# A change to a kernel

A Trainium2 kernel in raw Bass. Each change is traced through the code before it is run; then its result is given, and at the end why.

## The inputs

From the reference program:

~~~python
kernel_name = 'mk_conv_seq_d2_conv_nchw512_r4_c5bf84'
~~~

The reference program's inputs, by name, type and shape:

~~~text
x: float32 [8, 128, 32, 32]
L0_conv_ln1_g: float32 [128]
L0_conv_ln1_b: float32 [128]
L0_conv_in_w: float32 [384, 128]
L0_conv_in_b: float32 [384]
L0_conv_out_w: float32 [128, 128]
L0_conv_out_b: float32 [128]
L0_conv_ln2_g: float32 [128]
L0_conv_ln2_b: float32 [128]
L0_conv_fc1_w: float32 [256, 128]
L0_conv_fc1_b: float32 [256]
L0_conv_fc2_w: float32 [128, 256]
L0_conv_fc2_b: float32 [128]
L1_conv_wq: float32 [64, 128]
L1_conv_bq: float32 [64]
L1_conv_wk: float32 [64, 128]
L1_conv_bk: float32 [64]
L1_conv_wv: float32 [64, 128]
L1_conv_bv: float32 [64]
L1_conv_wo: float32 [128, 64]
L1_conv_bo: float32 [128]
~~~

## The kernel

This version passes the check below. Parts that the changes do not touch are left out, as marked.

~~~python
from contextlib import ExitStack
import concourse.bass as bass
from concourse import mybir
F32 = mybir.dt.float32
F32R = mybir.dt.float32r
BF16 = mybir.dt.bfloat16
ACT = mybir.ActivationFunctionType
ALU = mybir.AluOpType
AXIS_X = mybir.AxisListType.X
IMAGES, C, SIDE = 8, 128, 32
WIN = 8
KEYS = WIN * WIN
TOKENS = SIDE * SIDE
HALF = TOKENS // 2
WH = HALF // KEYS
PAIRS = WH // 2
HEADS, DH = 8, 16
QUADS = 4
HIDDEN = 256
E = 64
# ... lines 21 to 23 left out
Q_, K_, O_, F1_, F2_ = 0, 1, 2, 3, 5
class Loop:
    def __init__(self, eng, i):
        self.eng, self.i, self.kept = eng, i, {}
    def number(self, a, b):
        if isinstance(self.i, int):
            return a * self.i + b
        if (a, b) not in self.kept:
            self.kept[a, b] = self.eng.snap(self.i * a + b)
        return self.kept[a, b]
    def half(self, c):
        return Half(self, c)
# ... lines 36 to 38 left out
    def image(self, c, times=1):
        return self.number(times, times * (c + 1))
    def follows(self, c):
        return not isinstance(self.i, int) or self.i + c >= 0
class Half:
# ... lines 44 to 61 stand in the diff
    ctx = ExitStack()
    with ctx:
        def sb(name, shape, dt=F32):
            return ctx.enter_context(nc.sbuf_tensor(name, shape, dt))
        def sem(name):
            return ctx.enter_context(nc.semaphore(name))
        def sems(name, n):
            return [sem(f"{name}{k}") for k in range(n)]
# ... lines 70 to 77 left out
        G1, B1, G2, B2, INB, OUTB, FC1B, FC2B, BO, BQ = 0, 1, 2, 3, 4, 7, 8, 10, 11, 12
        kv_bias = sb("kv_bias", [128, 2 * E])
        wT = sb("wT", [128, 10, C])
        w_full = sb("w_full", [128, 7, C])
        wh = sb("wh", [128, 7, C], F32R)
        wl = sb("wl", [128, 7, C], F32R)
        wv_cols = sb("wv_cols", [128, C])
# ... lines 85 to 87 left out
        head_a = sb("head_a", [128, 2])
        ident = sb("ident", [128, 128])
# ... lines 90 to 95 stand in the diff
        mv1 = sb("mv1", [128, 4, 2])
        rstd1 = sb("rstd1", [128, 4])
        xn_tok = sb("xn_tok", [128, 4, C])
        xn = sb("xn", [C, HALF])
        xn_h = sb("xn_h", [C, HALF], F32R)
        xn_l = sb("xn_l", [C, HALF], F32R)
        q_h = sb("q_h", [C, HALF], F32R)
        q_l = sb("q_l", [C, HALF], F32R)
        k_h = sb("k_h", [C, HALF], F32R)
        k_l = sb("k_l", [C, HALF], F32R)
        v_tok = sb("v_tok", [128, PAIRS, C])
        qd_h = sb("qd_h", [C, 2, QUADS, HALF], F32R)
        qd_l = sb("qd_l", [C, 2, QUADS, HALF], F32R)
        kd_h = sb("kd_h", [C, 2, WH, 2, KEYS], F32R)
        kd_l = sb("kd_l", [C, 2, WH, 2, KEYS], F32R)
# ... lines 111 to 141 left out
        p_score = bank("p_score")
        p_scoreT = bank("p_scoreT")
        p_attn = bank("p_attn")
# ... lines 145 to 156 stand in the diff
        xnT_ready, xn_high, xn_low, xn_full = sem("xnT_ready"), sem("xn_high"), sem("xn_low"), sem("xn_full")
        q_ready, q_high, q_low, k_ready, k_high, k_low = (
# ... lines 159 to 164 stand in the diff
        attn_ready, inv_ready, o_tok_ready = sems("attn_ready", 4), sems("inv_ready", 4), sems("o_tok_ready", 4)
        oT_ready, o_high, o_low, proj_ready, y1_ready = (
            sem("oT_ready"), sem("o_high"), sem("o_low"), sem("proj_ready"), sem("y1_ready"))
        yT_ready, ln2_stats, ln2_mv, ln2_var, ln2_rstd, yn_tok_set = (
            sem("yT_ready"), sem("ln2_stats"), sem("ln2_mv"), sem("ln2_var"), sem("ln2_rstd"), sem("yn_tok_set"))
        ynT_ready, yn_high, yn_low = sem("ynT_ready"), sem("yn_high"), sem("yn_low")
        fc1_ready, hid_high, hid_full, hid_low = sems("fc1_ready", 2), sems("hid_high", 2), sems("hid_full", 2), sems("hid_low", 2)
        fc2_ready, y2_ready, y2_high, y2_low = sem("fc2_ready"), sem("y2_ready"), sem("y2_high"), sem("y2_low")
        kv_ready, kv_kept = sem("kv_ready"), sem("kv_kept")
        kvT_ready, kvT_kept, bT_ready, bT_kept = sem("kvT_ready"), sem("kvT_kept"), sem("bT_ready"), sem("bT_kept")
        mT_ready, mT_kept, m_high, m_low, d_kept = sem("mT_ready"), sem("mT_kept"), sem("m_high"), sem("m_low"), sem("d_kept")
        fin_ready, fin_kept = sems("fin_ready", 2), sems("fin_kept", 2)
# ... lines 177 to 183 stand in the diff
            return half.rearrange("p (v win row c) -> p v win row c", v=2, win=4, row=WIN)[:, v]
        def in_rows(half, v):
# ... lines 186 to 191 stand in the diff
            step_even(first, more=True, c=False)
            step_odd(first, more=True, d=False)
# ... lines 194 to 202 left out
        def _(sp):
            def load(dst, src, done=w_dma):
                sp.dma_start(dst, src).then_inc(done, 16)
            def column(v, n=1):
                return v.rearrange("(n p) -> p n", n=n)
# ... lines 208 to 218 stand in the diff
            with nc.allow_non_contiguous_dma(reason="biases and gains, one element per partition"):
                load(col(B1), column(ln1_b), qkv_w_dma)
# ... lines 221 to 227 left out
            load(kv_rows[E:2 * E, :], wv)
            load(wo_rows[:, 0:E], wo)
# ... lines 230 to 241 stand in the diff
                    sp.wait_ge(scoreT_ready[PAIRS - 1], h.n(2))
                for j in range(QUADS):
                    head_pair = slice(32 * j, 32 * j + 32)
                    sp.dma_start(qd_h[head_pair, h.par, j, :].bitcast(F32), q_h[head_pair, :].bitcast(F32)
                                 ).then_inc(q_high_dma, 16)
                sp.wait_ge(q_low, h.n())
                for j in range(QUADS):
                    head_pair = slice(32 * j, 32 * j + 32)
                    sp.dma_start(qd_l[head_pair, h.par, j, :].bitcast(F32), q_l[head_pair, :].bitcast(F32)
                                 ).then_inc(q_low_dma, 16)
            def spread_v(h):
                sp.wait_ge(v_kept, h.n())
                if h.follows(2):
                    sp.wait_ge(attn_ready[PAIRS - 1], h.n(2))
                slot = vd[:, h.par].rearrange("row (p win) a d j -> row p win a (d j)", win=2)
                for a in range(2):
                    for win in range(2):
                        sp.dma_start(slot[64 * a:64 * a + 64, :, win, a, 0:KEYS],
                                     v_tok[64 * win:64 * win + 64, :, 64 * a:64 * a + 64]).then_inc(v_dma, 16)
            def store(loop, c):
                for half in range(2):
                    dst = out.rearrange("b c (h row) win -> b h c (row win)", h=2)[loop.number(1, c), half]
# ... lines 264 to 276 stand in the diff
            def step_odd(loop, more, d):
                if more:
# ... lines 279 to 283 left out
            def epilogue(loop):
                store(loop, 0)
                for half in range(2):
                    sp.wait_ge(out_dma[half], 16 * IMAGES)
            images(sp, prologue, step_even, step_odd, epilogue)
        @block.gpsimd
        def _(pool):
            pool.memset(ident[:], 0.0).then_inc(ident_set, 1)
# ... lines 292 to 295 left out
            pool.tensor_scalar(neg_ident[:], ident[:], -1.0, None, ALU.mult).then_inc(const_ready, 1)
# ... lines 297 to 315 stand in the diff
                pool.wait_ge(mv_set, h.n())
# ... lines 317 to 323 left out
            def k_low_block(h):
                if h.follows(2):
                    pool.wait_ge(scoreT_ready[PAIRS - 1], h.n(2))
                pool.wait_ge(k_low, h.n())
                waited()
                pool.tensor_scalar(kd_l[:, h.par, :, 0, :], k_l[:].bitcast(F32).rearrange("p (win k) -> p win k", k=KEYS),
                                   head_a[:, 0:1], None, ALU.mult).then_inc(kd_low[0], 1)
# ... lines 331 to 341 left out
            def rstd1_of(h):
# ... lines 343 to 367 stand in the diff
                    rstd2_of(Part(loop, 0))
                if with_c:
# ... lines 370 to 382 left out
        def _(pe):
            def three_passes(dst, blocks, moving):
# ... lines 385 to 387 left out
                    last = pe.matmul(dst, weight, moving_part, start=k == 0, stop=k == len(passes) - 1)
# ... lines 389 to 405 stand in the diff
                    pe.transpose(p_c[k // 4][:, C * (k % 4):C * (k % 4) + C], weight, ident[:])
                pe.transpose(p_c[1][:, 2 * C:3 * C], wo_rows[:], ident[:]).then_inc(wT_ready, 1)
            def load_biases():
                pe.wait_ge(wT_kept, 2)
                pe.wait_ge(bias_kept, 1)
                for k in range(2):
# ... lines 412 to 438 stand in the diff
                pe.wait_ge(q_low, h.n())
                for p in range(PAIRS):
                    last = pe.matmul(p_a[0][:, C * p:C * p + C], xn[:, C * p:C * p + C], wv_cols[:],
                                     start=True, stop=True)
# ... lines 443 to 449 stand in the diff
                        pe.wait_ge(max_ready[PAIRS - 1], h.n(1))
                else:
                    pe.wait_ge(max_ready[p - 1], h.n())
                for j in range(QUADS):
                    for win, rows in ((1, 2 * KEYS), (0, KEYS)):
                        last = pe.matmul(p_score[0:rows, 2 * KEYS * j:2 * KEYS * (j + 1)],
                                         qd_h[:, h.par, j, 2 * KEYS * p:2 * KEYS * p + rows],
                                         kd_h[:, h.par, 2 * p + win], start=True, stop=True)
# ... lines 458 to 467 stand in the diff
                        pe.wait_ge(probs_ready[PAIRS - 1], h.n(1))
# ... lines 469 to 554 left out
            def d_bT(loop, c):
                pe.wait_ge(kvT_kept, loop.image(c))
                pe.sem_inc(pe_waits, 1)
# ... lines 558 to 563 stand in the diff
                if half == 0:
# ... lines 565 to 572 left out
            def prologue(loop):
# ... lines 574 to 592 stand in the diff
                    c_transpose(c)
# ... lines 594 to 600 stand in the diff
                if with_tail:
                    c_fc2(tail)
                b_attn(b, 0)
                if with_c:
# ... lines 605 to 611 stand in the diff
                b_score(b, 3)
# ... lines 613 to 618 left out
                    d_bT(loop, -1)
# ... lines 620 to 625 stand in the diff
                    c_back(c)
# ... lines 627 to 634 left out
                if with_c:
                    c_fc1(c, 0)
# ... lines 637 to 642 stand in the diff
            def step_odd(loop, more, d):
                step(loop, loop.half(1), more, more, True, d, d, not more)
            def epilogue(loop):
# ... lines 646 to 667 left out
                pe.wait_ge(v_kept, 2 * IMAGES)
# ... lines 669 to 671 left out
        def _(act):
            def load_exp_table(h):
                if h.follows(1):
                    act.wait_ge(exp_table, h.n(1))
                act.activation(table_sink[:, 0:1], ident[:, 0:1], ACT.Exp).then_inc(exp_table, 1)
            def load_silu_table(h):
# ... lines 678 to 683 stand in the diff
                    act.wait_ge(q_ready, h.n(1))
                if h.follows(1):
                    act.wait_ge(v_ready, h.n(1))
                for dst, done in ((xn_h, xn_high), (xn, xn_full)):
                    for v in range(2):
                        last = act.activation(in_windows(dst[:], v), in_rows(p_a[1][:], v), ACT.Copy)
                    last.then_inc(done, 1)
# ... lines 691 to 697 stand in the diff
                if h.follows(1):
                    act.wait_ge(kd_high[0], h.n(1))
                if h.follows(1):
                    act.wait_ge(kd_high[1], h.n(1))
                act.activation(k_h[:], p_a[1][:], ACT.Identity, bias=qkv_b[:, 1:2]).then_inc(k_high, 1)
            def a_k_block(h, a):
                if h.follows(2):
                    act.wait_ge(scoreT_ready[PAIRS - 1], h.n(2))
                act.wait_ge(k_high, h.n())
                act.activation(kd_h[:, h.par, :, a, :], k_h[:].bitcast(F32).rearrange("p (win k) -> p win k", k=KEYS),
                               ACT.Copy, scale=head_a[:, a:a + 1]).then_inc(kd_high[a], 1)
# ... lines 709 to 752 left out
            def d_out(loop, c, half):
                act.wait_ge(fin_ready[half], loop.image(c))
                if loop.follows(c - 1):
                    act.wait_ge(out_dma[half], loop.image(c - 1, times=16))
# ... lines 757 to 760 left out
            def prologue(loop):
# ... lines 762 to 768 stand in the diff
                a_k(a)
# ... lines 770 to 792 stand in the diff
                    c_o(Part(loop, 0))
# ... lines 794 to 824 left out
            images(act, prologue, step_even, step_odd, epilogue)
# ... lines 826 to 853 stand in the diff
            def head_columns():
                dve.wait_ge(ident_set, 2)
                heads = ident[:].rearrange("p (j a d) -> p a j d", j=QUADS, a=2)
# ... lines 857 to 872 stand in the diff
                    last = dve.bn_stats(stats[:, t, :], src[:, C * t:C * t + C])
                last.then_inc(stats_set, 1)
# ... lines 875 to 882 left out
            def normalise(h, dst, src, mv, rstd, rstd_set, done, read):
                dve.wait_ge(rstd_set, h.n())
                if h.follows(1):
                    dve.wait_ge(read, h.n(1))
                for t in h.tiles:
                    last = dve.tensor_scalar(dst[:, t, :], src[:, C * t:C * t + C], mv[:, t, 0:1], rstd[:, t:t + 1],
# ... lines 889 to 911 stand in the diff
                dve.wait_ge(k_high, h.n())
                if h.follows(1):
                    dve.wait_ge(kd_low[0], h.n(1))
                if h.follows(1):
# ... lines 916 to 927 stand in the diff
                    if h.follows(1):
# ... lines 929 to 1014 left out
            def d_out_last(loop):
                dve.wait_ge(fin_ready[1], loop.image(0))
                dve.wait_ge(out_dma[1], loop.image(-1, times=16))
                for v in range(2):
                    last = dve.tensor_scalar(in_rows(out_sb[:, 1, :], v), in_windows(p_a[0][:], v), d_col[:, 0:1],
# ... lines 1020 to 1046 stand in the diff
                b_widen(b, 1)
# ... lines 1048 to 1065 stand in the diff
                    d_kvT(loop, -1)
                if with_c:
# ... lines 1068 to 1087 left out
                if with_last:
# ... lines 1089 to 1094 stand in the diff
            def step_odd(loop, more, d):
# ... lines 1096 to 1138 left out
~~~

## The check

Each version is built for the chip and then run in the instruction-level simulator with its race detector on. The run must end, and the outputs must be finite and agree with the reference within bounds. A version can fail by a data race, a semaphore race, a deadlock, NaN or inf, wrong values, a read of memory that it has not written, or a refusal by the build. The simulator fills memory that was never written with NaN and refuses most reads of bytes that still belong to an earlier tile.

## Change 1, to the kernel above

~~~diff
--- before.py
+++ after.py
@@ -44,18 +44,22 @@
     tiles, cols, early = range(4), slice(0, HALF), False
     def __init__(self, loop, c):
         self.loop, self.c, self.par = loop, c, c % 2
-    def n(self, back=0, times=1):
-        return self.loop.number(2 * times, times * (self.c - back + 1))
+    def n(self, back=0, times=1, less=0):
+        return self.loop.number(2 * times, times * (self.c - back + 1) - less)
     def of_parity(self, back=0, times=1):
         return self.loop.number(times, times * ((self.c - back) // 2 + 1))
     def follows(self, back):
         return not isinstance(self.loop.i, int) or 2 * self.loop.i + self.c - back >= 0
+    def first_image(self):
+        return not self.follows(2)
+    def second(self):
+        return self.follows(1) and not self.follows(2)
 class Part(Half):
     def __init__(self, loop, part):
         super().__init__(loop, 1)
         self.part, self.early = part, part == 0
         self.tiles, self.cols = range(2 * part, 2 * part + 2), slice(part * HALF // 2, (part + 1) * HALF // 2)
-    def n(self, back=0, times=1):
+    def n(self, back=0, times=1, less=0):
         return times * (2 * IMAGES - back + (0 if back else self.part))
 def build(nc, x, ln1_g, ln1_b, in_w, in_b, out_w, out_b, ln2_g, ln2_b, fc1_w, fc1_b, fc2_w, fc2_b,
           wq, bq, wk, bk, wv, bv, wo, bo, out):
@@ -90,6 +94,7 @@
         neg_ident = sb("neg_ident", [128, 128], BF16)
         minus_half = sb("minus_half", [128, 4])
         table_sink = sb("table_sink", [128, 3])
+        x_first = sb("x_first", [C, 2, HALF])
         x_in = sb("x_in", [C, 2, HALF])
         x_res = sb("x_res", [C, 2, HALF])
         stats1 = sb("stats1", [128, 4, 6])
@@ -145,12 +150,12 @@
         p_a = [bank("p_a0"), bank("p_a1")]
         p_c = [bank("p_c0"), bank("p_c1")]
         p_d = bank("p_d")
-        qkv_w_dma, w_dma = sem("qkv_w_dma"), sem("w_dma")
+        qkv_w_dma, w_dma, w_late_dma = sem("qkv_w_dma"), sem("w_dma"), sem("w_late_dma")
         ident_set, const_ready = sem("ident_set"), sem("const_ready")
         q_zero_set, v_const_set = sems("q_zero_set", 2), sem("v_const_set")
         wT_ready, wT_kept, bias_ready, bias_kept = sem("wT_ready"), sem("wT_kept"), sem("bias_ready"), sem("bias_kept")
         ob_kept, w_scaled, w_high, w_ready = sem("ob_kept"), sem("w_scaled"), sem("w_high"), sem("w_ready")
-        x_dma = sems("x_dma", 2)
+        x_dma, x_first_dma = sems("x_dma", 2), sems("x_first_dma", 2)
         x_res_set = sem("x_res_set")
         xT_ready, ln1_stats, ln1_mv, ln1_var, ln1_rstd, xn_tok_set = (
             sem("xT_ready"), sem("ln1_stats"), sem("ln1_mv"), sem("ln1_var"), sem("ln1_rstd"), sem("xn_tok_set"))
@@ -159,6 +164,7 @@
             sem("q_ready"), sem("q_high"), sem("q_low"), sem("k_ready"), sem("k_high"), sem("k_low"))
         v_ready, v_kept = sem("v_ready"), sem("v_kept")
         q_high_dma, q_low_dma, v_dma = sem("q_high_dma"), sem("q_low_dma"), sem("v_dma")
+        first_q_high_dma, first_q_low_dma = sems("first_q_high_dma", 2), sem("first_q_low_dma")
         kd_high, kd_low = sems("kd_high", 2), sems("kd_low", 2)
         score_ready, max_ready, max_wide_ready = sems("score_ready", 4), sems("max_ready", 4), sems("max_wide_ready", 4)
         scoreT_ready, probs_ready = sems("scoreT_ready", 4), sems("probs_ready", 4)
@@ -177,7 +183,8 @@
         out_dma = sems("out_dma", 2)
         exp_table, silu_table = sem("exp_table"), sem("silu_table")
         pool_waits, pe_waits, dve_waits = sem("pool_waits"), sem("pe_waits"), sem("dve_waits")
-        QKV_W_LOADS, W_LOADS = 4, 17
+        Q_HIGH_ELSEWHERE, Q_LOW_ELSEWHERE = 2, 1
+        QKV_W_LOADS, W_LOADS, W_LATE_LOADS = 4, 12, 5
         def col(k, n=1, rows=128):
             return cols[0:rows, k:k + n]
         def in_windows(half, v):
@@ -186,6 +193,12 @@
             return half.rearrange("p (v row win c) -> p v win row c", v=2, row=WIN, win=4)[:, v]
         def c_banks(h):
             return p_a if h.early else p_c
+        def x_of(h):
+            return (x_first if h.first_image() else x_in)[:, h.par, :]
+        def x_landed(h):
+            return (x_first_dma[h.par], 16) if h.first_image() else (x_dma[h.par], h.of_parity(2, times=16))
+        def norm_banks(h):
+            return p_c if h.second() else p_a
         def images(eng, prologue, step_even, step_odd, epilogue):
             prologue(Loop(eng, 0))
             first, last = Loop(eng, 0), Loop(eng, IMAGES - 1)
@@ -208,11 +221,11 @@
             x_rows = x.rearrange("b c (h row) win -> b h c (row win)", h=2)
             def load_x(h):
                 src = x_rows[h.loop.number(1, h.c // 2), h.par]
-                if h.follows(2):
+                if h.follows(4):
                     sp.wait_ge(xT_ready, h.n(2))
-                if h.follows(2):
+                if h.follows(4):
                     sp.wait_ge(x_res_set, h.n(2))
-                sp.dma_start(x_in[:, h.par, :], src).then_inc(x_dma[h.par], 16)
+                sp.dma_start(x_of(h), src).then_inc(x_landed(h)[0], 16)
             first = Loop(sp, 0)
             load_x(first.half(0))
             load(in_w_rows[:], in_w.rearrange("(n p) c -> p n c", n=3), qkv_w_dma)
@@ -230,12 +243,26 @@
             load(wo_rows[:, E:2 * E], wo)
             load(wq_rows[:], wq)
             with nc.allow_non_contiguous_dma(reason="biases and gains, one element per partition"):
-                for k, v, n in ((OUTB, out_b, 1), (G2, ln2_g, 1), (B2, ln2_b, 1), (FC1B, fc1_b, 2), (FC2B, fc2_b, 1),
-                                (BO, bo, 1)):
+                for k, v, n in ((OUTB, out_b, 1), (G2, ln2_g, 1), (B2, ln2_b, 1), (FC1B, fc1_b, 2)):
                     load(col(k, n), column(v, n))
-                load(col(BQ, rows=E), column(bq))
-            load(kv_bias[:, 0:E], bass.AP(bk.tensor, 0, [[0, 128], [1, E]]))
-            load(kv_bias[:, E:2 * E], bass.AP(bv.tensor, 0, [[0, 128], [1, E]]))
+            def load_late():
+                with nc.allow_non_contiguous_dma(reason="biases, one element per partition"):
+                    load(col(FC2B), column(fc2_b), w_late_dma)
+                    load(col(BO), column(bo), w_late_dma)
+                    load(col(BQ, rows=E), column(bq), w_late_dma)
+                load(kv_bias[:, 0:E], bass.AP(bk.tensor, 0, [[0, 128], [1, E]]), w_late_dma)
+                load(kv_bias[:, E:2 * E], bass.AP(bv.tensor, 0, [[0, 128], [1, E]]), w_late_dma)
+            def spread_first_q(h):
+                sp.wait_ge(q_high, h.n())
+                for j in range(2):
+                    head_pair = slice(32 * j, 32 * j + 32)
+                    sp.dma_start(qd_h[head_pair, h.par, j, :].bitcast(F32), q_h[head_pair, :].bitcast(F32)
+                                 ).then_inc(q_high_dma, 16)
+                sp.wait_ge(q_low, h.n())
+                for j in range(3):
+                    head_pair = slice(32 * j, 32 * j + 32)
+                    sp.dma_start(qd_l[head_pair, h.par, j, :].bitcast(F32), q_l[head_pair, :].bitcast(F32)
+                                 ).then_inc(q_low_dma, 16)
             def spread_q(h):
                 sp.wait_ge(q_high, h.n())
                 if h.follows(2):
@@ -264,13 +291,15 @@
                     sp.wait_ge(fin_kept[half], loop.image(c))
                     sp.dma_start(dst, out_sb[:, half, :]).then_inc(out_dma[half], 16)
             def prologue(loop):
+                load_x(loop.half(2))
                 sp.wait_ge(q_zero_set[0], 2)
-                spread_q(loop.half(0))
+                spread_first_q(loop.half(0))
                 sp.wait_ge(v_const_set, 5)
                 spread_v(loop.half(0))
+                load_late()
                 sp.wait_ge(q_zero_set[1], 2)
             def step_even(loop, more, c):
-                if more:
+                if more and c:
                     load_x(loop.half(2))
                 spread_q(loop.half(1))
                 spread_v(loop.half(1))
@@ -297,19 +326,18 @@
             pool.memset(minus_half[:], -0.5).then_inc(const_ready, 1)
             pool.memset(vd[:], 0.0).then_inc(v_const_set, 1)
             pool.wait_ge(v_const_set, 1)
-            for a in range(2):
-                for s in range(2):
+            def set_sum_columns(s):
+                for a in range(2):
                     pool.memset(vd[64 * a:64 * a + 64, s, :, a, DH, :], 1.0).then_inc(v_const_set, 1)
-            pool.wait_ge(v_const_set, 5)
             def waited():
                 pool.sem_inc(pool_waits, 1)
             def residual(h):
-                pool.wait_ge(x_dma[h.par], h.of_parity(times=16))
+                pool.wait_ge(*x_landed(h))
                 if h.follows(2):
                     pool.wait_ge(y1_ready, h.n(2))
                 waited()
                 for v in range(2):
-                    last = pool.tensor_scalar(in_windows(x_res[:, h.par, :], v), in_rows(x_in[:, h.par, :], v),
+                    last = pool.tensor_scalar(in_windows(x_res[:, h.par, :], v), in_rows(x_of(h), v),
                                               out_b2[:, 0:1], None, ALU.add)
                 last.then_inc(x_res_set, 1)
             def rstd(h, mv, mv_set, var_set, out_, out_set, read):
@@ -343,25 +371,52 @@
                 rstd(h, mv1, ln1_mv, ln1_var, rstd1, ln1_rstd, xn_tok_set)
             def rstd2_of(h):
                 rstd(h, mv2, ln2_mv, ln2_var, rstd2, ln2_rstd, yn_tok_set)
+            def qkv_weights_low():
+                pool.wait_ge(w_high, 1)
+                pool.tensor_tensor(wl[:, 0:2], w_full[:, 0:2], wh[:, 0:2].bitcast(F32), ALU.subtract).then_inc(w_ready, 1)
+            def weights_low():
+                pool.wait_ge(w_high, 2)
+                pool.tensor_tensor(wl[:, 2:7], w_full[:, 2:7], wh[:, 2:7].bitcast(F32), ALU.subtract).then_inc(w_ready, 1)
+            def spread_first_q(h):
+                pool.wait_ge(q_zero_set[0], 2)
+                pool.wait_ge(q_high, h.n())
+                for j in range(2, QUADS):
+                    head_pair = slice(32 * j, 32 * j + 32)
+                    pool.dma_start(qd_h[head_pair, h.par, j, :].bitcast(F32), q_h[head_pair, :].bitcast(F32)
+                                   ).then_inc(first_q_high_dma[j - 2], 16)
+                pool.wait_ge(q_low, h.n())
+                head_pair = slice(32 * (QUADS - 1), 32 * QUADS)
+                pool.dma_start(qd_l[head_pair, h.par, QUADS - 1, :].bitcast(F32), q_l[head_pair, :].bitcast(F32)
+                               ).then_inc(first_q_low_dma, 16)
             def prologue(loop):
                 rstd1_of(loop.half(0))
+                qkv_weights_low()
+                pool.wait_ge(w_ready, 1)
+                set_sum_columns(0)
+                set_sum_columns(1)
+                pool.wait_ge(v_const_set, 5)
+                rstd1_of(loop.half(1))
+                spread_first_q(loop.half(0))
                 pool.memset(qd_h[:, 1].bitcast(F32), 0.0).then_inc(q_zero_set[1], 1)
                 pool.memset(qd_l[:, 1].bitcast(F32), 0.0).then_inc(q_zero_set[1], 1)
-                k_low_block(loop.half(0))
-                rstd1_of(loop.half(1))
-                pool.wait_ge(ob_kept, 1)
-                residual(loop.half(0))
             def step(loop, b, with_a, with_next, with_c, with_tail, with_last=False):
                 a, next_a, c, tail = loop.half(b.c + 1), loop.half(b.c + 2), loop.half(b.c - 1), loop.half(b.c - 2)
                 if with_tail:
                     y2_low_part(tail)
                 if with_c:
                     rstd2_of(c)
+                if with_c and not with_tail:
+                    residual(b)
+                if with_a and with_c:
+                    residual(a)
                 if with_a:
-                    residual(a)
                     k_low_block(a)
                 if with_next:
                     rstd1_of(next_a)
+                if not with_c:
+                    weights_low()
+                    pool.wait_ge(ob_kept, 1)
+                    residual(b)
                 if with_c:
                     hidden_low(c, 0)
                 if with_last:
@@ -389,17 +444,20 @@
                 return last
             def weights(b):
                 return wh[:, b, :], wl[:, b, :]
-            def load_qkv_weights():
+            def load_qkv_weights(other):
                 pe.wait_ge(qkv_w_dma, 16 * QKV_W_LOADS)
                 for k in range(3):
                     last = pe.transpose(p_score[:, C * k:C * k + C], in_w_rows[:, k, :], ident[:])
                 last.then_inc(wT_ready, 1)
+                a_transpose(other)
                 pe.wait_ge(wT_kept, 1)
                 for k in range(3):
                     last = pe.matmul(p_d[:, k:k + 1], wT[:, k, :], col(B1), start=True, stop=True)
                 last.then_inc(bias_ready, 1)
             def load_weights():
                 pe.wait_ge(w_dma, 16 * W_LOADS)
+                pe.wait_ge(xn_tok_set, 2)
+                pe.wait_ge(xn_full, 2)
                 blocks = [out_w_rows[:]] + [fc1_rows[:, k, :] for k in range(2)] + \
                          [fc2_rows[:, 0:C], fc2_rows[:, C:2 * C]] + [kv_rows[:]]
                 for k, weight in enumerate(blocks):
@@ -412,27 +470,32 @@
                     pe.matmul(p_d[:, 3 + k:4 + k], wT[:, 4 + k, :], col(B2), start=True, stop=True)
                 pe.matmul(p_d[:, 8:9], wT[:, 3, :], qkv_b[:, 2:3], start=True, stop=True).then_inc(bias_ready, 1)
             def a_transpose(h):
-                pe.wait_ge(x_dma[h.par], h.of_parity(times=16))
-                if h.follows(1):
+                pe.wait_ge(*x_landed(h))
+                if h.follows(2):
                     pe.wait_ge(v_kept, h.n(1))
                 for t in range(4):
-                    last = pe.transpose(p_a[0][:, C * t:C * t + C], x_in[:, h.par, C * t:C * t + C], ident[:])
+                    last = pe.transpose(norm_banks(h)[0][:, C * t:C * t + C], x_of(h)[:, C * t:C * t + C], ident[:])
                 last.then_inc(xT_ready, 1)
             def a_back(h):
                 pe.wait_ge(xn_tok_set, h.n())
-                if h.follows(1):
+                if h.follows(2):
                     pe.wait_ge(k_high, h.n(1))
-                if h.follows(1):
+                if h.follows(2):
                     pe.wait_ge(k_low, h.n(1))
                 for t in range(4):
-                    last = pe.transpose(p_a[1][:, C * t:C * t + C], xn_tok[:, t, :], ident[:])
+                    last = pe.transpose(norm_banks(h)[1][:, C * t:C * t + C], xn_tok[:, t, :], ident[:])
                 last.then_inc(xnT_ready, 1)
             def a_q(h):
                 pe.wait_ge(xn_high, h.n())
                 pe.wait_ge(xn_low, h.n())
+                if h.second():
+                    pe.wait_ge(v_kept, h.n(1))
                 three_passes(p_a[0][:], [weights(Q_)], [(xn_h[:], xn_l[:])]).then_inc(q_ready, 1)
             def a_k(h):
                 pe.wait_ge(xn_full, h.n())
+                if h.second():
+                    pe.wait_ge(k_high, h.n(1))
+                    pe.wait_ge(k_low, h.n(1))
                 three_passes(p_a[1][:], [weights(K_)], [(xn_h[:], xn_l[:])]).then_inc(k_ready, 1)
             def a_v(h):
                 pe.wait_ge(q_high, h.n())
@@ -443,7 +506,10 @@
                 last.then_inc(v_ready, 1)
             def b_score(h, p):
                 if p == 0:
-                    pe.wait_ge(q_high_dma, h.n(times=16 * QUADS))
+                    pe.wait_ge(q_high_dma, h.n(times=16 * QUADS, less=16 * Q_HIGH_ELSEWHERE))
+                    if not h.follows(1):
+                        pe.wait_ge(first_q_high_dma[0], 16)
+                        pe.wait_ge(first_q_high_dma[1], 16)
                     pe.wait_ge(kd_high[0], h.n())
                     pe.wait_ge(kd_high[1], h.n())
                     if h.follows(1):
@@ -458,10 +524,9 @@
                 last.then_inc(score_ready[p], 1)
             def b_scoreT(h, p):
                 if p == 0:
-                    pe.wait_ge(q_high_dma, h.n(times=16 * QUADS))
-                    pe.wait_ge(kd_high[0], h.n())
-                    pe.wait_ge(kd_high[1], h.n())
-                    pe.wait_ge(q_low_dma, h.n(times=16 * QUADS))
+                    pe.wait_ge(q_low_dma, h.n(times=16 * QUADS, less=16 * Q_LOW_ELSEWHERE))
+                    if not h.follows(1):
+                        pe.wait_ge(first_q_low_dma, 16)
                     pe.wait_ge(kd_low[0], h.n())
                     pe.wait_ge(kd_low[1], h.n())
                     if h.follows(1):
@@ -558,6 +623,8 @@
                 pe.matmul(p_d[0:E, 0:C], kvT[:], wT[:, 9, :], start=True, stop=True).then_inc(bT_ready, 1)
             def d_mT(loop, c):
                 pe.wait_ge(bT_kept, loop.image(c))
+                if not loop.follows(c - 1):
+                    pe.wait_ge(w_late_dma, 16 * W_LATE_LOADS)
                 pe.matmul(p_d[:, 0:C], wq_rows[:], bT[:], start=True, stop=True)
                 pe.matmul(p_d[:, C:C + 1], bT[:], col(BQ, rows=E), start=True, stop=True).then_inc(mT_ready, 1)
             def d_final(loop, c, half, dst):
@@ -574,19 +641,19 @@
                 a = loop.half(0)
                 pe.wait_ge(ident_set, 2)
                 a_transpose(a)
-                load_qkv_weights()
+                load_qkv_weights(loop.half(1))
                 a_back(a)
                 pe.wait_ge(w_ready, 1)
                 a_q(a)
                 a_k(a)
+                a_back(loop.half(1))
                 a_v(a)
-                load_weights()
-                a_transpose(loop.half(1))
-                load_biases()
                 pe.wait_ge(const_ready, 4)
             def step(loop, b, with_a, with_next, with_c, with_tail, with_d, with_last=False):
                 a, next_a, c, tail = loop.half(b.c + 1), loop.half(b.c + 2), loop.half(b.c - 1), loop.half(b.c - 2)
                 b_score(b, 0)
+                if not with_c:
+                    a_q(a)
                 if with_a and with_c:
                     a_back(a)
                 if with_c:
@@ -594,7 +661,7 @@
                 b_score(b, 1)
                 b_scoreT(b, 0)
                 if not with_c:
-                    a_back(a)
+                    a_k(a)
                 if with_c:
                     c_project(c)
                 b_score(b, 2)
@@ -605,7 +672,7 @@
                     c_yT(c)
                 if with_tail:
                     c_kv(tail)
-                if with_a:
+                if with_a and with_c:
                     a_q(a)
                     a_k(a)
                 b_scoreT(b, 1)
@@ -620,6 +687,8 @@
                 b_scoreT(b, 2)
                 if with_d:
                     d_mT(loop, -1)
+                if not with_c:
+                    load_weights()
                 if with_next:
                     a_transpose(next_a)
                 if with_c:
@@ -637,6 +706,8 @@
                     c_fc1(c, 1)
                 if with_d:
                     d_final(loop, -1, 1, p_d)
+                if not with_c:
+                    load_biases()
                 b_attn(b, 3)
             def step_even(loop, more, c):
                 step(loop, loop.half(0), True, more, c, c, False)
@@ -678,6 +749,38 @@
                 if h.follows(1):
                     act.wait_ge(silu_table, h.n(1))
                 act.activation(table_sink[:, 1:2], ident[:, 0:1], ACT.Silu).then_inc(silu_table, 1)
+            def load_qkv_weights():
+                act.wait_ge(wT_ready, 1)
+                act.activation(wT[:, 0:3, :], p_score[:, 0:3 * C], ACT.Copy).then_inc(wT_kept, 1)
+                act.wait_ge(wT_kept, 1)
+                act.activation(w_full[:, Q_:K_ + 1, :], wT[:, 0:2, :], ACT.Copy, scale=col(G1)).then_inc(w_scaled, 1)
+                act.activation(wv_cols[:].rearrange("p (a d j) -> p a d j", a=2, d=DH),
+                               wT[:, 2, :].rearrange("p (j a d) -> p a d j", j=QUADS, a=2), ACT.Copy, scale=col(G1))
+                act.wait_ge(w_scaled, 1)
+                act.activation(wh[:, 0:2], w_full[:, 0:2], ACT.Copy).then_inc(w_high, 1)
+            def load_weights():
+                act.wait_ge(wT_ready, 2)
+                act.activation(wT[:, 3:7, :], p_c[0][:], ACT.Copy)
+                act.activation(wT[:, 7:10, :], p_c[1][:, 0:3 * C], ACT.Copy).then_inc(wT_kept, 1)
+                act.wait_ge(wT_kept, 2)
+                act.activation(w_full[:, O_, :], wT[:, 3, :], ACT.Copy)
+                act.activation(w_full[:, F1_:F1_ + 2, :], wT[:, 4:6, :], ACT.Copy, scale=col(G2))
+                act.activation(w_full[:, F2_:F2_ + 2, :], wT[:, 6:8, :], ACT.Copy).then_inc(w_scaled, 1)
+                act.wait_ge(w_scaled, 2)
+                act.activation(wh[:, 2:7], w_full[:, 2:7], ACT.Copy).then_inc(w_high, 1)
+            def first_xn(h):
+                act.wait_ge(xnT_ready, h.n())
+                if h.follows(1):
+                    act.wait_ge(q_ready, h.n(1))
+                if h.follows(1):
+                    act.wait_ge(v_ready, h.n(1))
+                for v in range(2):
+                    last = act.activation(in_windows(xn_h[:], v), in_rows(norm_banks(h)[1][:], v), ACT.Copy)
+                last.then_inc(xn_high, 1)
+                act.wait_ge(xn_low, h.n())
+                for v in range(2):
+                    last = act.activation(in_windows(xn[:], v), in_rows(norm_banks(h)[1][:], v), ACT.Copy)
+                last.then_inc(xn_full, 1)
             def a_xn(h):
                 act.wait_ge(xnT_ready, h.n())
                 if h.follows(1):
@@ -691,7 +794,10 @@
             def a_q(h):
                 act.wait_ge(q_ready, h.n())
                 if h.follows(1):
-                    act.wait_ge(q_high_dma, h.n(1, times=16 * QUADS))
+                    act.wait_ge(q_high_dma, h.n(1, times=16 * QUADS, less=16 * Q_HIGH_ELSEWHERE))
+                if h.second():
+                    act.wait_ge(first_q_high_dma[0], 16)
+                    act.wait_ge(first_q_high_dma[1], 16)
                 act.activation(q_h[:], p_a[0][:], ACT.Identity, bias=qkv_b[:, 0:1]).then_inc(q_high, 1)
             def a_k(h):
                 act.wait_ge(k_ready, h.n())
@@ -762,7 +868,10 @@
                 a = loop.half(0)
                 act.wait_ge(ident_set, 2)
                 act.activation(table_sink[:, 2:3], ident[:, 0:1], ACT.Exp)
-                a_xn(a)
+                act.activation(qd_l[:, 0], ident[:, 0:1].unsqueeze(2).to_broadcast([128, QUADS, HALF]), ACT.Copy, scale=0.0
+                               ).then_inc(q_zero_set[0], 1)
+                load_qkv_weights()
+                first_xn(a)
                 act.wait_ge(const_ready, 4)
                 act.wait_ge(bias_kept, 1)
                 a_q(a)
@@ -770,23 +879,32 @@
                 a_k_block(a, 0)
                 a_k_block(a, 1)
                 a_v(a)
+                first_xn(loop.half(1))
             def step(loop, b, with_a, with_next, with_c, with_tail, with_d, with_last=False):
                 a, next_a, c, tail = loop.half(b.c + 1), loop.half(b.c + 2), loop.half(b.c - 1), loop.half(b.c - 2)
                 load_exp_table(b)
-                if with_a:
+                if with_a and with_c:
                     a_xn(a)
+                if not with_c:
+                    a_q(a)
                 b_exp(b, 0)
+                if not with_c:
+                    a_k(a)
+                    a_k_block(a, 0)
                 b_widen(b, 2)
                 if with_tail:
                     c_y2(tail)
-                if with_a:
+                if with_a and with_c:
                     a_q(a)
                     a_k(a)
                 b_exp(b, 1)
+                if with_a and with_c:
+                    a_k_block(a, 0)
                 if with_a:
-                    a_k_block(a, 0)
                     a_v(a)
                 b_exp(b, 2)
+                if not with_c:
+                    load_weights()
                 if with_c:
                     c_yn(c)
                 if with_last:
@@ -826,28 +944,11 @@
         @block.vector
         def _(dve):
             dve.memset(qd_h[:, 0].bitcast(F32), 0.0).then_inc(q_zero_set[0], 1)
-            dve.memset(qd_l[:, 0].bitcast(F32), 0.0).then_inc(q_zero_set[0], 1)
-            def load_qkv_weights():
-                dve.wait_ge(wT_ready, 1)
-                dve.tensor_copy(wT[:, 0:3, :], p_score[:, 0:3 * C]).then_inc(wT_kept, 1)
-                dve.wait_ge(wT_kept, 1)
-                dve.tensor_scalar(w_full[:, Q_:K_ + 1, :], wT[:, 0:2, :], col(G1), None, ALU.mult)
-                dve.tensor_scalar(wv_cols[:].rearrange("p (a d j) -> p a d j", a=2, d=DH),
-                                  wT[:, 2, :].rearrange("p (j a d) -> p a d j", j=QUADS, a=2), col(G1), None, ALU.mult
-                                  ).then_inc(w_scaled, 1)
-                dve.wait_ge(w_scaled, 1)
-                dve.tensor_copy(wh[:, 0:2], w_full[:, 0:2]).then_inc(w_high, 1)
-                dve.wait_ge(w_high, 1)
-                dve.tensor_tensor(wl[:, 0:2], w_full[:, 0:2], wh[:, 0:2].bitcast(F32), ALU.subtract
-                                  ).then_inc(w_ready, 1)
             def load_qkv_biases():
                 dve.wait_ge(bias_ready, 1)
                 dve.tensor_tensor(qkv_b[:], p_d[:, 0:3], col(INB, 3), ALU.add).then_inc(bias_kept, 1)
-            def load_weights():
-                dve.wait_ge(wT_ready, 2)
-                dve.tensor_copy(wT[:, 3:7, :], p_c[0][:])
-                dve.tensor_copy(wT[:, 7:10, :], p_c[1][:, 0:3 * C]).then_inc(wT_kept, 1)
             def load_biases():
+                dve.wait_ge(w_late_dma, 16 * W_LATE_LOADS)
                 dve.wait_ge(bias_ready, 2)
                 dve.tensor_tensor(fc1_b2[:], p_d[:, 3:5], col(FC1B, 2), ALU.add)
                 dve.tensor_tensor(out_b2[:], p_d[:, 8:9], col(OUTB), ALU.add).then_inc(ob_kept, 1)
@@ -857,16 +958,6 @@
                 for a in range(2):
                     dve.tensor_reduce(head_a[:, a:a + 1], heads[:, a], mybir.AxisListType.XY, ALU.add
                                       ).then_inc(const_ready, 1)
-            def split_weights():
-                dve.wait_ge(wT_kept, 2)
-                dve.tensor_copy(w_full[:, O_, :], wT[:, 3, :])
-                dve.tensor_scalar(w_full[:, F1_:F1_ + 2, :], wT[:, 4:6, :], col(G2), None, ALU.mult)
-                dve.tensor_copy(w_full[:, F2_:F2_ + 2, :], wT[:, 6:8, :]).then_inc(w_scaled, 1)
-                dve.wait_ge(w_scaled, 2)
-                dve.tensor_copy(wh[:, 2:7], w_full[:, 2:7]).then_inc(w_high, 1)
-                dve.wait_ge(w_high, 2)
-                dve.tensor_tensor(wl[:, 2:7], w_full[:, 2:7], wh[:, 2:7].bitcast(F32), ALU.subtract
-                                  ).then_inc(w_ready, 1)
             def statistics(h, src, ready, stats, stats_set):
                 dve.wait_ge(ready, h.n())
                 for t in h.tiles:
@@ -889,23 +980,25 @@
                                              ALU.subtract, ALU.mult)
                 last.then_inc(done, 1)
             def a_stats(h):
-                statistics(h, p_a[0], xT_ready, stats1, ln1_stats)
+                statistics(h, norm_banks(h)[0], xT_ready, stats1, ln1_stats)
             def a_aggregate(h):
                 aggregate(h, stats1, ln1_stats, mv1, ln1_mv, xn_tok_set)
             def a_norm(h):
-                normalise(h, xn_tok, p_a[0], mv1, rstd1, ln1_rstd, xn_tok_set, xnT_ready)
+                normalise(h, xn_tok, norm_banks(h)[0], mv1, rstd1, ln1_rstd, xn_tok_set, xnT_ready)
             def a_xn(h):
-                dve.wait_ge(xn_full, h.n())
+                dve.wait_ge(xn_high if h.first_image() else xn_full, h.n())
                 if h.follows(1):
                     dve.wait_ge(k_ready, h.n(1))
                 for v in range(2):
-                    last = dve.tensor_tensor(in_windows(xn_l[:], v), in_rows(p_a[1][:], v),
+                    last = dve.tensor_tensor(in_windows(xn_l[:], v), in_rows(norm_banks(h)[1][:], v),
                                              in_windows(xn_h[:].bitcast(F32), v), ALU.subtract)
                 last.then_inc(xn_low, 1)
             def a_q(h):
                 dve.wait_ge(q_high, h.n())
                 if h.follows(1):
-                    dve.wait_ge(q_low_dma, h.n(1, times=16 * QUADS))
+                    dve.wait_ge(q_low_dma, h.n(1, times=16 * QUADS, less=16 * Q_LOW_ELSEWHERE))
+                if h.second():
+                    dve.wait_ge(first_q_low_dma, 16)
                 dve.scalar_tensor_tensor(q_l[:], p_a[0][:], qkv_b[:, 0:1], q_h[:].bitcast(F32),
                                          ALU.add, ALU.subtract).then_inc(q_low, 1)
             def a_k(h):
@@ -916,12 +1009,12 @@
                     dve.wait_ge(kd_low[1], h.n(1))
                 dve.scalar_tensor_tensor(k_l[:], p_a[1][:], qkv_b[:, 1:2], k_h[:].bitcast(F32),
                                          ALU.add, ALU.subtract).then_inc(k_low, 1)
-            def a_k_low_block(h):
+            def a_k_low_block(h, a=1):
                 if h.follows(2):
                     dve.wait_ge(scoreT_ready[PAIRS - 1], h.n(2))
                 dve.wait_ge(k_low, h.n())
-                dve.tensor_scalar(kd_l[:, h.par, :, 1, :], k_l[:].bitcast(F32).rearrange("p (win k) -> p win k", k=KEYS),
-                                  head_a[:, 1:2], None, ALU.mult).then_inc(kd_low[1], 1)
+                dve.tensor_scalar(kd_l[:, h.par, :, a, :], k_l[:].bitcast(F32).rearrange("p (win k) -> p win k", k=KEYS),
+                                  head_a[:, a:a + 1], None, ALU.mult).then_inc(kd_low[a], 1)
             def b_max(h, p):
                 dve.wait_ge(score_ready[p], h.n())
                 if p < 2:
@@ -1020,27 +1113,27 @@
                                              None, ALU.add)
                 last.then_inc(fin_kept[1], 1)
             def prologue(loop):
-                a = loop.half(0)
+                a, other = loop.half(0), loop.half(1)
+                head_columns()
                 a_stats(a)
                 a_aggregate(a)
-                load_qkv_weights()
                 a_norm(a)
+                a_stats(other)
+                a_aggregate(other)
                 load_qkv_biases()
-                head_columns()
                 a_xn(a)
+                a_norm(other)
                 a_q(a)
                 a_k(a)
-                a_k_low_block(a)
-                load_weights()
-                a_stats(loop.half(1))
-                a_aggregate(loop.half(1))
-                load_biases()
+                a_k_low_block(a, 0)
+                a_k_low_block(a, 1)
+                a_xn(other)
             def step(loop, b, with_a, with_next, with_c, with_tail, with_d, with_last=False):
                 a, next_a, c, tail = loop.half(b.c + 1), loop.half(b.c + 2), loop.half(b.c - 1), loop.half(b.c - 2)
                 b_max(b, 0)
                 b_widen(b, 0)
                 if not with_c:
-                    a_norm(a)
+                    a_q(a)
                 if with_c:
                     c_o(c)
                 b_max(b, 1)
@@ -1048,18 +1141,16 @@
                 if with_c:
                     c_y1(c)
                 b_max(b, 2)
-                if with_a:
+                if with_a and with_c:
                     a_xn(a)
                 if with_tail:
                     c_y2(tail)
                 b_norm(b, 0)
-                if not with_c:
-                    split_weights()
                 if with_c:
                     c_stats(c)
                 if with_tail:
                     c_kv(tail)
-                if with_a:
+                if with_a and with_c:
                     a_q(a)
                 b_max(b, 3)
                 if with_d:
@@ -1089,6 +1180,8 @@
                     c_y1(Part(loop, 0))
                 if with_next:
                     a_norm(next_a)
+                if not with_c:
+                    load_biases()
                 b_norm(b, 3)
             def step_even(loop, more, c):
                 step(loop, loop.half(0), True, more, c, c, False)
~~~

### Trace

1. The diff in order.
- `Half.n` gains `less`; `first_image`, `second` are new.
- New SBUF `x_first`; new semaphores `w_late_dma`, `x_first_dma`, `first_q_high_dma`, `first_q_low_dma`. `W_LOADS` becomes 12, with 5 late loads.
- SP: `load_x` picks its buffer, five loads move late, and half 0 of q is spread partly by SP and partly by Pool.
- Pool: sum columns, residual order, both `wl` splits and three DMAs.
- PE: half 1 is transposed in the prologue through `p_c`; `load_weights` and `load_biases` move into the first step.
- ACT: zeroes `qd_l[:, 0]`, takes over weight copies, scalings and `wh`; `first_xn` is new.
- DVE: loses weight work, makes both low k blocks of half 0, and handles half 1 earlier.

2. x buffers. Halves 0 and 1 satisfy `not self.follows(2)`, so they use `x_first` and target 16. Half 2 gives `of_parity(2, times=16)` = 0+16 = 16. Half 3 gives 16*((3-2)//2+1) = 16. At i=1, c=0 the value is 16+0, and c=1 gives 16+0. In the register loop `follows` is always true, so `x_in` is chosen, which is right from image 1 on. The prologue loads half 2 and `if more and c` skips it in the first even step, so it is loaded once. Half 4 waits `xT_ready` 3 and `x_res_set` 3, exactly half 2's readers. Half 3 needs no wait because `x_in[:, 1]` is fresh.

3. q counts. SP issues two high DMAs and three low ones for half 0: 32 and 48. `h.n(times=64, less=32)` gives 32 and `less=16` gives 48. Half 1 gives 96 and 112, matching 32+64 and 48+64. Pool's three DMAs have separate semaphores at 16 each. Could q_h be overwritten under Pool's DMA? ACT `a_q` for half 1 waits both `first_q_high_dma`; DVE waits `first_q_low_dma` before q_l. PE waits for the two high ones before `b_score(b, 0)` and for the low one before `b_scoreT(b, 0)`, so `scoreT_ready[3]` also covers the overwrite of `qd_h[:, 0]` and `qd_l[:, 0]` by half 2.
The waits removed from `b_scoreT(b, 0)` were already met by `b_score(b, 0)` earlier in the PE stream.

4. Zeroing. ACT writes `qd_l[:, 0]` from ident times 0.0 after `ident_set` 2; DVE writes `qd_h[:, 0]`. Each increments `q_zero_set[0]` once, and both SP and Pool wait for 2 before their DMAs. Ident is finite, so 0 results. The broadcast is [128, 1, 1] to [128, 4, 512], a legal stride-0 input.

5. First weights. PE fills `p_score`, ACT waits `wT_ready` 1 and copies, then waits `wT_kept` 1. `wv_cols` has no increment of its own; does PE see it? ACT is a strict FIFO queue by the Trainium skill's ScalarE/VectorE queue note, and `wh` with `w_high`, then `q_high`, come after it; PE `a_v` waits `q_high`. This is the pattern `last.then_inc` already used for grouped writes. Pool computes `wl` after `w_high` 1; it touches only SBUF. PE waits `w_ready` 1. `p_score` is safe for scores, since PE waited `wT_kept` 1.

6. Prologue banks. Half 1's transpose goes to `p_c[0]`, fresh. `a_back(0)` goes to `p_a[1]`; ACT reads it for `xn_h`, DVE waits `xn_high`, ACT waits `xn_low` before reading again. The two engines never read one bank together, which the Trainium skill's PSUM page gives as a collision. PE `a_q(0)` overwrites `p_a[0]` after `xn_tok_set` 1 (via `a_back`), and `a_k(0)` overwrites `p_a[1]` after `xn_full` 1. Half 1 uses `p_c[1]` with the same chain at count 2.
ACT `first_xn(1)` overwrites `xn_h` and `xn` after `q_ready` 1 and `v_ready` 1; v is the last PE reader. DVE overwrites `xn_l` after `k_ready` 1, which follows q on PE.

7. Is there a cycle in the prologue? PE: x0, weights, x1, biases, back0, q0, k0, back1, v0. DVE: stats0, norm0, stats1, bias, xn0, norm1, q0, k0, low blocks, xn1. norm1 needs `ln1_rstd` 2; Pool gets there after `w_high` 1 and its memsets, needing `ln1_mv` 2 from DVE earlier. back1 needs norm1, which needs `xnT_ready` 1 from back0. v0 needs DVE q0. ACT ends with `first_xn(1)`, whose `xn_low` 2 comes from DVE's last call. No cycle.

8. First step, half 1. PE `a_q(1)` overwrites `p_a[0]` after `v_kept` 1, and `a_k(1)` overwrites `p_a[1]` after `k_high` and `k_low` 1. ACT runs q1, exp 0, k1; PE runs score 0, q1, score 1, scoreT 0, k1, score 2. DVE runs max 0, q1, max 1, max 2. Each need is met by an earlier item: score 1 needs max 0, exp 0 needs scoreT 0, and k1 needs nothing after it. `q_h` reuse against DVE's half 0 read closes through `q_low` 1, `v_ready`, `v_kept`, `q_ready` 2. `k_h` reuse closes through `k_low` 1.
`kd_low[0]` gets 1 from DVE and 2 from Pool; Pool first waits `k_low` 2, which DVE issues after waiting for `kd_low[0]` 1, so the increments are ordered.

9. Remaining weights. Loads: 17-5 = 12. PE waits 192, `xn_tok_set` 2 and `xn_full` 2 before filling `p_c`, closing half 1's reads of both banks. ACT copies and increments `wT_kept` to 2, splits w_full, and `w_high` becomes 2; Pool gives `w_ready` 2. PE `load_biases` waits `wT_kept` 2, so later `p_c` writes follow the copies. The c-stage wait for `w_ready` 2 lies in omitted lines and is unchanged; the old code counted to 2 with the same semaphore.
DVE `load_biases` waits `bias_ready` 2 and all 80 of `w_late_dma`. SP issues those after `spread_v(0)`, which needs only `v_kept` 1 and Pool's sum columns. PE reaches `load_biases` before `b_attn(b, 3)`, and DVE before `b_norm(b, 3)`, so neither blocks the other. `p_d` is read before the last `b_norm`, whose result step 1 consumes. PE `d_mT` adds its own wait at image 1 for BQ if the index there is a plain integer (`follows(-2)` false for i=1).

10. Pool residuals. Step 0: low block 1, rstd of half 2, `wl`, `ob_kept` 1, residual 0. rstd of half 2 needs PE `a_transpose(2)`, placed before PE `load_biases`, and DVE's stats, before its `load_biases`. Step 1: rstd2 of half 0 needs only x_res of half 0; then residual 1, and residual 2 after `y1_ready` 1. Step 2's half 1 finds `x_res_set` 2 in time. Every half gets one residual, in order.

11. `x_first` adds 4096 bytes per partition; the total cannot be formed because allocations are left out. Six more semaphores are added; the visible ones leave room below the 256 on the core, of which some are reserved.

12. Forecast: no fault was found. The riskiest new accesses are half 1's use of `p_c` followed by the weight transposes, closed by `pe.wait_ge(xn_full, 2)`, and the Pool DMAs from `q_h`, closed by the two `first_q_high_dma` waits. What remains is omitted code: SBUF total and the `w_ready` 2 wait. The version is expected to pass.

Verdict before the run: it passes the check (chance of passing: 83 in 100).

### Result

The version passed the check. It also gave the right result on a Trainium2 chip.

## Why change 1 passed

A near version failed with a semaphore race:

~~~text
SemaphoreRace: SP (I-70) increments semaphore 116:x_dma0 from 16 to 32 and is not ordered after PE (I-465)'s wait for it >= 16, which can be met by SP (I-52) (incremented it to 16) and also by this update: on hardware the wait may pass after either.
~~~

From that version to this one (the hunks that bear on the fault; 9 others are left out):

~~~diff
--- before.py
+++ after.py
@@ -156,5 +156,5 @@
         wT_ready, wT_kept, bias_ready, bias_kept = sem("wT_ready"), sem("wT_kept"), sem("bias_ready"), sem("bias_kept")
         ob_kept, w_scaled, w_high, w_ready = sem("ob_kept"), sem("w_scaled"), sem("w_high"), sem("w_ready")
-        x_dma = sems("x_dma", 2)
+        x_dma, x_first_dma = sems("x_dma", 2), sems("x_first_dma", 2)
         x_res_set = sem("x_res_set")
         xT_ready, ln1_stats, ln1_mv, ln1_var, ln1_rstd, xn_tok_set = (
@@ -194,4 +196,6 @@
         def x_of(h):
             return (x_first if h.first_image() else x_in)[:, h.par, :]
+        def x_landed(h):
+            return (x_first_dma[h.par], 16) if h.first_image() else (x_dma[h.par], h.of_parity(2, times=16))
         def norm_banks(h):
             return p_c if h.second() else p_a
@@ -222,5 +226,5 @@
                 if h.follows(4):
                     sp.wait_ge(x_res_set, h.n(2))
-                sp.dma_start(x_of(h), src).then_inc(x_dma[h.par], 16)
+                sp.dma_start(x_of(h), src).then_inc(x_landed(h)[0], 16)
             first = Loop(sp, 0)
             load_x(first.half(0))
@@ -329,5 +333,5 @@
                 pool.sem_inc(pool_waits, 1)
             def residual(h):
-                pool.wait_ge(x_dma[h.par], h.of_parity(times=16))
+                pool.wait_ge(*x_landed(h))
                 if h.follows(2):
                     pool.wait_ge(y1_ready, h.n(2))
@@ -467,5 +471,5 @@
                 pe.matmul(p_d[:, 8:9], wT[:, 3, :], qkv_b[:, 2:3], start=True, stop=True).then_inc(bias_ready, 1)
             def a_transpose(h):
-                pe.wait_ge(x_dma[h.par], h.of_parity(times=16))
+                pe.wait_ge(*x_landed(h))
                 if h.follows(2):
                     pe.wait_ge(v_kept, h.n(1))
~~~

The easiest place to break was the unguarded early load. The new SP prologue calls `load_x(loop.half(2))`, and since `h.follows(4)` is false there, it waits for nobody. The bytes are safe because half 2 goes to `x_in` and half 0 to `x_first`.

The count needs its own protection. In the near version both loads raised `x_dma[h.par]`, so the load behind SP (I-70) took `x_dma0` from 16 to 32 with nothing ordering it after PE (I-465)'s wait for 16. That wait is likely `a_transpose` of half 0. It could be met by half 2's increments while half 0's data was incomplete.

The rule comes from the message, and the Trainium skill's DMA page agrees: two DMAs in flight on one semaphore can fill each other's count.

`x_landed` now gives half 0 `x_first_dma[0]`, raised once to 16. `x_dma[0]` reaches 16 by half 2 alone. Half 4 raises it to 32 only after `xT_ready` 3 and `x_res_set` 3, which follow both consumers' waits for 16.

The kernel before the change used one semaphore too, but `if h.follows(2)` made half 2's load wait for `xT_ready` and `x_res_set` 1.

The trace in hindsight. The forecast was right. Step 2 decided it, with the targets 16 and 16 and half 4's waits at 3. It argued from fresh bytes, though, and never said why half 2's unguarded load needs a semaphore apart from half 0's. Step 12 omits that risk too.

The recount agrees: q targets 32, 96, 48 and 112, six new semaphores, 4096 bytes for `x_first`.

Step 9's `d_mT` wait "at image 1" assumes a plain integer index there, and the loop lines are left out. DVE's `w_late_dma` wait in `load_biases` also guards those loads. The `w_ready` 2 wait and the SBUF total rested on left-out lines too; the pass settles that the build had room.

To carry over. When a change issues a DMA earlier by giving it a fresh buffer and dropping its waits, check the semaphore as well as the bytes: if an earlier load's wait is still pending on the same semaphore, and the new load is not ordered after the increments which that wait counts, the new load's increments can meet it.
